# Cross-attention: the value products of two head groups share one PSUM bank fill and one evacuation, with the block exchange and VectorE order rescheduled to match

A Trainium2 kernel in raw Bass, reviewed for correctness before it was run.

## The reference

~~~python
import numpy as np
import jax
import jax.numpy as jnp
def _softmax(x, axis=-1):
    return jax.nn.softmax(x, axis=axis)
def _gelu(x):
    return jax.nn.gelu(x, approximate=True)
def _silu(x):
    return jax.nn.silu(x)
def _sigmoid(x):
    return jax.nn.sigmoid(x)
def _layernorm(x, axis=-1, eps=1e-05):
    m = jnp.mean(x, axis=axis, keepdims=True)
    v = jnp.var(x, axis=axis, keepdims=True)
    return (x - m) / jnp.sqrt(v + eps)
def _scatter_add(tgt, idx, src, axis=0):
    return tgt.at[idx].add(src)
def _segment_sum(src, seg, n):
    return jax.ops.segment_sum(src, seg, n)
kernel_name = 'mk_perceiver_d1_seqx_r2_e221ca'
def setup_inputs(seed: int=0):
    np.random.seed(seed)
    _w = jnp.asarray
    def _rec_inputs():
        import jax
        import jax.numpy as jnp
        _rk = jax.random.key(seed)
        x = -0.0003929 + 0.9999 * jax.random.normal(jax.random.fold_in(_rk, 1), (32, 64, 512), jnp.float32)
        _lenS = 64 - jax.random.randint(jax.random.fold_in(_rk, 7), (32,), 0, max(1, 64 // 4) + 1, jnp.int32)
        _lenS2 = 512 - jax.random.randint(jax.random.fold_in(_rk, 8), (32,), 0, max(1, 512 // 4) + 1, jnp.int32)
        _ctx_768P = jax.random.normal(jax.random.fold_in(_rk, 11), (32, 16, 384), jnp.float32)
        _ctx_768c = jax.random.dirichlet(jax.random.fold_in(_rk, 511), 0.3 * jnp.ones((16,), jnp.float32), (32, 512))
        _ctx_768t = jnp.einsum('bsk,bkd->bsd', _ctx_768c, _ctx_768P)
        _ctx_768t = _ctx_768t * jax.lax.rsqrt(jnp.mean(jnp.square(_ctx_768t)) + 1e-12) * 0.953939
        ctx_768 = 0.00095986 + 0.999812 * (_ctx_768t + 0.3 * jax.random.normal(jax.random.fold_in(_rk, 611), (32, 512, 384), jnp.float32))
        _validS = jnp.arange(64)[None, :] < _lenS[:, None]
        _validS2 = jnp.arange(512)[None, :] < _lenS2[:, None]
        _causal = jnp.tril(jnp.ones((64, 64), dtype=bool))
        mask_BxS2_bf1 = jnp.ones((32, 512), dtype=bool)
        return (x, ctx_768, mask_BxS2_bf1)
    x, ctx_768, mask_BxS2_bf1 = _rec_inputs()
    def _L0_xattn_setup():
        import jax, jax.numpy as jnp
        import numpy as np
        DIM = 512
        CTX_DIM = 384
        HEADS = 16
        key = jax.random.key(seed)
        ks = jax.random.split(key, 7)
        B, N, M = (4, 2048, 128)
        x = jax.random.normal(ks[0], (B, N, DIM), dtype=jnp.float32)
        context = jax.random.normal(ks[1], (B, M, CTX_DIM), dtype=jnp.float32)
        context_mask = jnp.ones((B, M), dtype=bool)
        s_d = 1.0 / np.sqrt(DIM)
        s_c = 1.0 / np.sqrt(CTX_DIM)
        Wq = jax.random.normal(ks[2], (DIM, DIM), dtype=jnp.float32) * s_d
        Wk = jax.random.normal(ks[3], (CTX_DIM, DIM), dtype=jnp.float32) * s_c
        Wv = jax.random.normal(ks[4], (CTX_DIM, DIM), dtype=jnp.float32) * s_c
        Wo = jax.random.normal(ks[5], (DIM, DIM), dtype=jnp.float32) * s_d
        return {'x': x, 'context': context, 'context_mask': context_mask, 'Wq': Wq, 'Wk': Wk, 'Wv': Wv, 'Wo': Wo}
    _L0_xattn_all = _L0_xattn_setup()
    _L0_xattn_in = {k: v for k, v in _L0_xattn_all.items() if k in ('Wq', 'Wk', 'Wv', 'Wo')}
    del _L0_xattn_all
    def _L0_attn_setup():
        import jax, jax.numpy as jnp
        import numpy as np
        D_MODEL = 512
        NUM_HEADS = 16
        D_K = 512
        D_V = 512
        D_IN = 512
        THETA = 10000.0
        B, S = (2, 1024)
        def _rope(t, theta):
            hd = t.shape[-1]
            inv_freq = 1.0 / theta ** (jnp.arange(0, hd, 2, dtype=jnp.float32) / hd)
            pos = jnp.arange(t.shape[-2], dtype=jnp.float32)
            ang = pos[:, None] * inv_freq[None, :]
            cos, sin = (jnp.cos(ang), jnp.sin(ang))
            tp = t.reshape(t.shape[:-1] + (hd // 2, 2))
            t0, t1 = (tp[..., 0], tp[..., 1])
            out = jnp.stack([t0 * cos - t1 * sin, t0 * sin + t1 * cos], axis=-1)
            return out.reshape(t.shape)
        key = jax.random.key(seed)
        k1, k2, k3, k4, k5 = jax.random.split(key, 5)
        std_qkv = (2.0 / (D_IN + D_K)) ** 0.5
        std_o = (2.0 / (D_V + D_MODEL)) ** 0.5
        x = jax.random.normal(k1, (B, S, D_IN), jnp.float32)
        wq = jax.random.normal(k2, (D_IN, D_K), jnp.float32) * std_qkv
        wk = jax.random.normal(k3, (D_IN, D_K), jnp.float32) * std_qkv
        wv = jax.random.normal(k4, (D_IN, D_V), jnp.float32) * std_qkv
        wo = jax.random.normal(k5, (D_V, D_MODEL), jnp.float32) * std_o
        return {'x': x, 'wq': wq, 'wk': wk, 'wv': wv, 'wo': wo}
    _L0_attn_all = _L0_attn_setup()
    _L0_attn_in = {k: v for k, v in _L0_attn_all.items() if k in ('wq', 'wk', 'wv', 'wo')}
    del _L0_attn_all
    def _L0_ffn_setup():
        import jax, jax.numpy as jnp
        import numpy as np
        CAPACITY_FACTOR = 0.5
        key = jax.random.key(seed)
        ks = jax.random.split(key, 5)
        B, S, D, F = (4, 2048, 512, 2048)
        scale_in = 1.0 / np.sqrt(D)
        scale_ff = 1.0 / np.sqrt(F)
        return {'hidden_states': jax.random.normal(ks[0], (B, S, D), dtype=jnp.float32), 'w_router': jax.random.normal(ks[1], (D,), dtype=jnp.float32) * scale_in, 'W1': jax.random.normal(ks[2], (D, F), dtype=jnp.float32) * scale_in, 'b1': jnp.zeros((F,), dtype=jnp.float32), 'W2': jax.random.normal(ks[3], (F, D), dtype=jnp.float32) * scale_ff, 'b2': jnp.zeros((D,), dtype=jnp.float32)}
    _L0_ffn_all = _L0_ffn_setup()
    _L0_ffn_in = {k: v for k, v in _L0_ffn_all.items() if k in ('w_router', 'W1', 'b1', 'W2', 'b2')}
    del _L0_ffn_all
    return {'x': x, 'ctx_768': ctx_768, 'mask_BxS2_bf1': mask_BxS2_bf1, 'L0_xattn_Wq': _L0_xattn_in['Wq'], 'L0_xattn_Wk': _L0_xattn_in['Wk'], 'L0_xattn_Wv': _L0_xattn_in['Wv'], 'L0_xattn_Wo': _L0_xattn_in['Wo'], 'L0_attn_wq': _L0_attn_in['wq'], 'L0_attn_wk': _L0_attn_in['wk'], 'L0_attn_wv': _L0_attn_in['wv'], 'L0_attn_wo': _L0_attn_in['wo'], 'L0_ffn_w_router': _L0_ffn_in['w_router'], 'L0_ffn_W1': _L0_ffn_in['W1'], 'L0_ffn_b1': _L0_ffn_in['b1'], 'L0_ffn_W2': _L0_ffn_in['W2'], 'L0_ffn_b2': _L0_ffn_in['b2']}
def reference(x, ctx_768, mask_BxS2_bf1, L0_xattn_Wq, L0_xattn_Wk, L0_xattn_Wv, L0_xattn_Wo, L0_attn_wq, L0_attn_wk, L0_attn_wv, L0_attn_wo, L0_ffn_w_router, L0_ffn_W1, L0_ffn_b1, L0_ffn_W2, L0_ffn_b2):
    import jax
    import jax.numpy as jnp
    def _L0_xattn_ref(x, context, context_mask, Wq, Wk, Wv, Wo):
        import jax, jax.numpy as jnp
        import numpy as np
        DIM = 512
        CTX_DIM = 384
        HEADS = 16
        B, N, _ = x.shape
        M = context.shape[1]
        hd = DIM // HEADS
        scale = hd ** (-0.5)
        q = (x @ Wq).reshape(B, N, HEADS, hd).transpose(0, 2, 1, 3)
        k = (context @ Wk).reshape(B, M, HEADS, hd).transpose(0, 2, 1, 3)
        v = (context @ Wv).reshape(B, M, HEADS, hd).transpose(0, 2, 1, 3)
        scores = jnp.einsum('bhid,bhjd->bhij', q, k) * scale
        max_neg = -jnp.finfo(scores.dtype).max
        scores = jnp.where(context_mask[:, None, None, :], scores, max_neg)
        attn = jax.nn.softmax(scores, axis=-1)
        out = jnp.einsum('bhij,bhjd->bhid', attn, v)
        out = out.transpose(0, 2, 1, 3).reshape(B, N, DIM)
        return out @ Wo
    def _L0_attn_ref(x, wq, wk, wv, wo):
        import jax, jax.numpy as jnp
        import numpy as np
        D_MODEL = 512
        NUM_HEADS = 16
        D_K = 512
        D_V = 512
        D_IN = 512
        THETA = 10000.0
        B, S = (2, 1024)
        def _rope(t, theta):
            hd = t.shape[-1]
            inv_freq = 1.0 / theta ** (jnp.arange(0, hd, 2, dtype=jnp.float32) / hd)
            pos = jnp.arange(t.shape[-2], dtype=jnp.float32)
            ang = pos[:, None] * inv_freq[None, :]
            cos, sin = (jnp.cos(ang), jnp.sin(ang))
            tp = t.reshape(t.shape[:-1] + (hd // 2, 2))
            t0, t1 = (tp[..., 0], tp[..., 1])
            out = jnp.stack([t0 * cos - t1 * sin, t0 * sin + t1 * cos], axis=-1)
            return out.reshape(t.shape)
        b, s, _ = x.shape
        hd = D_K // NUM_HEADS
        hdv = D_V // NUM_HEADS
        q = jnp.einsum('bsd,de->bse', x, wq).reshape(b, s, NUM_HEADS, hd).transpose(2, 0, 1, 3)
        k = jnp.einsum('bsd,de->bse', x, wk).reshape(b, s, NUM_HEADS, hd).transpose(2, 0, 1, 3)
        v = jnp.einsum('bsd,de->bse', x, wv).reshape(b, s, NUM_HEADS, hdv).transpose(2, 0, 1, 3)
        q = _rope(q, THETA)
        k = _rope(k, THETA)
        scale = 1.0 / jnp.sqrt(jnp.asarray(hd, jnp.float32))
        scores = jnp.einsum('hbqd,hbkd->hbqk', q, k) * scale
        causal = jnp.tril(jnp.ones((s, s), dtype=bool))
        scores = jnp.where(causal, scores, -jnp.inf)
        attn = jax.nn.softmax(scores, axis=-1)
        o = jnp.einsum('hbqk,hbkd->hbqd', attn, v)
        o = o.transpose(1, 2, 0, 3).reshape(b, s, D_V)
        return jnp.einsum('bsd,de->bse', o, wo)
    def _L0_ffn_ref(hidden_states, w_router, W1, b1, W2, b2):
        import jax, jax.numpy as jnp
        import numpy as np
        CAPACITY_FACTOR = 0.5
        B, S, D = hidden_states.shape
        k = int(S * CAPACITY_FACTOR)
        scores = jnp.einsum('bsd,d->bs', hidden_states, w_router)
        top_scores, top_idx = jax.lax.top_k(scores, k)
        weights = jax.nn.sigmoid(top_scores)
        selected = jnp.take_along_axis(hidden_states, top_idx[:, :, None], axis=1)
        h = jax.nn.gelu(jnp.einsum('bkd,df->bkf', selected, W1) + b1)
        processed = jnp.einsum('bkf,fd->bkd', h, W2) + b2
        update = weights[:, :, None] * processed
        def scatter_one(xb, ib, ub):
            return xb.at[ib].add(ub)
        output = jax.vmap(scatter_one)(hidden_states, top_idx, update)
        return output
    x = x + _L0_xattn_ref(_layernorm(x, axis=-1), ctx_768, mask_BxS2_bf1, L0_xattn_Wq, L0_xattn_Wk, L0_xattn_Wv, L0_xattn_Wo)
    x = x + _L0_attn_ref(_layernorm(x, axis=-1), L0_attn_wq, L0_attn_wk, L0_attn_wv, L0_attn_wo)
    x = x + _L0_ffn_ref(_layernorm(x, axis=-1), L0_ffn_w_router, L0_ffn_W1, L0_ffn_b1, L0_ffn_W2, L0_ffn_b2)
    return x
_drawn_inputs = setup_inputs
def setup_inputs(seed=0):
    import zlib
    import numpy as np
    out = dict(_drawn_inputs(seed))
    spreads = {'L0_ffn_b1': (0.0, 0.571), 'L0_ffn_b2': (0.0, 0.398)}
    factors = {}
    for name, (base, spread) in spreads.items():
        noise = np.random.default_rng([zlib.crc32(name.encode()), seed]).standard_normal(out[name].shape)
        drawn = base * np.exp(spread * noise) if base else spread * noise
        out[name] = jnp.asarray(drawn.astype(out[name].dtype))
    for name, factor in factors.items():
        out[name] = (out[name] * factor).astype(out[name].dtype)
    return out
~~~

## The kernel before

This version passed the check below.

Parts that the change does not touch are left out, as marked.

~~~python
from contextlib import ExitStack
import numpy as np
import concourse.bass as bass
from concourse import mybir
F32 = mybir.dt.float32
F32R = mybir.dt.float32r
U8 = mybir.dt.uint8
U32 = mybir.dt.uint32
ALU = mybir.AluOpType
ACT = mybir.ActivationFunctionType
AX_X = mybir.AxisListType.X
P = 128
HEADS = 16
BIG = 1.0e30
LN_EPS = 1e-5
class Map:
    def __init__(self, nc, start):
        self.nc, self.at = nc, (start + 63) // 64 * 64
    def __call__(self, name, shape, dt):
        size = 1 if dt == U8 else 4
        for n in shape[1:]:
            size *= n
# ... lines 23 to 25 left out
def perceiver_layer(nc, x, ctxT, mask, wq, wk, wv, wo, aq, ak, av, ao, router, w1, b1, w2, b2,
                    cos_tab, sin_tab, causal, same_in, before_in, fold_in, slot_in, row_in, out):
    B, SQ, D = x.shape
    _, C, SK = ctxT.shape
    HD = D // HEADS
    DT, CT, KT = D // P, C // P, SK // P
    G = B * SQ // P
    BPG = P // SQ
    CH = 4
    NCH = G // CH
    PAIRS = HEADS // 2
    SCALE = float(HD) ** -0.5
# ... lines 38 to 41 left out
    with stack:
        def sem(name):
            return stack.enter_context(nc.semaphore(name))
# ... lines 45 to 47 left out
        psum = stack.enter_context(nc.psum_tensor("psum", [P, 8, 512], F32))
        bank = [psum[:, i, :] for i in range(8)]
        def at_least(eng, sem, value):
            if not isinstance(value, int) or value > 0:
                eng.wait_ge(sem, value)
        always = Map(nc, nc.sbuf_base)
# ... lines 54 to 92 left out
        LATER = 3 * 4 * DT * D
# ... lines 94 to 101 left out
        PT = m("PT", [P, 4, KT, P], F32)
        OT_h, OT_l = m("OT_h", [P, DT, BPG, SQ], F32R), m("OT_l", [P, DT, BPG, SQ], F32R)
        PT_end = m.at
        ctx_b = m("ctx_b", [P, 2, CT, SK], F32R)
# ... lines 106 to 119 left out
        blocks = [m("blocks0", [P, 4, 4, KT, HD], F32),
                  Map(nc, ctx_at + 2 * 4 * DT * D)("blocks1", [P, 4, 4, KT, HD], F32)]
        turned = [Map(nc, pt_at)("turned0", [P, 4, 4, KT, HD], F32),
                  Map(nc, kk_at + 2 * 4 * DT * D)("turned1", [P, 4, 4, KT, HD], F32)]
        assert ctx_at + LATER <= ctx_end
# ... lines 125 to 129 left out
        s_mb = sem("p2_mb")
        s_S, s_KV, s_T, s_PV, s_Wo = sem("p2_S"), sem("p2_KV"), sem("p2_T"), sem("p2_PV"), sem("p2_Wo")
        s_mx, s_ex, s_ri, s_pn = sem("p2_mx"), sem("p2_ex"), sem("p2_ri"), sem("p2_pn")
        s_Pt, s_Ke, s_Ve = sem("p2_Pt"), sem("p2_Ke"), sem("p2_Ve")
        s_bl = sem("p2_blocks")
        s_ex4 = [sem(f"p2_turned{q}") for q in range(4)]
        s_Oh, s_Ol = sem("p2_Oh"), sem("p2_Ol")
        s_x1 = sem("p2_x1")
        T_bank, PV_bank, KV_bank, S_bank, Wo_bank = bank[0], bank[1], bank[2:4], bank[4:8], bank[4]
        PRODUCTS = 3
        HALVES = 2
        GPT = BPG * HALVES
        GROUPS = G * GPT
        SLOTS = 4 * GROUPS
        ITEMS = 4 * GROUPS
        OWN = GPT * (G - 1)
        LAST_GROUP = G - 1, GPT - 1
        def item_of(q, m):
            b, a = q // HALVES % BPG, q % HALVES
            t = 2 + m % 2 if a == 0 else m % 2
            return "KKVV"[m], t, b if a == 0 else 1 - b
        def item_place(q, m):
            kind, t, par = item_of(q, m)
            return KT_sb[:, t, :] if kind == "K" else V_sb[:, par, t, :]
        def pe_item(pe, g, q, m, parts=range(CT)):
            kind, t, par = item_of(q, m)
            i = GPT * g + q
            y = ctx_b if par else ctx_a
            if 0 in parts:
                if q % HALVES and m == 0:
                    pe.wait_ge(s_cx, 2 * (BPG * g + q // HALVES + 2))
                if m >= 2:
                    pe.wait_ge(s_Ke, 2 * i + 1 + m)
                elif not (isinstance(i, int) and i < 0):
                    pe.wait_ge(s_Ve, 2 * i + 1 + m)
            for c in parts:
                if kind == "K":
                    ops = [(w[:, c, t * P:(t + 1) * P], y[:, e, c, :]) for w, e in ((wk_h, 0), (wk_l, 0), (wk_h, 1))]
                else:
                    ops = [(y[:, e, c, t * P:(t + 1) * P], w[:, c, :]) for w, e in ((wv_h, 0), (wv_l, 0), (wv_h, 1))]
                for n, (stat, mov) in enumerate(ops):
                    ins = pe.matmul(KV_bank[m % 2], stat, mov, start=(c == 0 and n == 0),
                                    stop=(c == CT - 1 and n == PRODUCTS - 1))
            if CT - 1 in parts:
                ins.then_inc(s_KV, 1)
        def pe_scores(pe, g, q, first, last=False):
            i, b, a = GPT * g + q, q // HALVES, q % HALVES
            if a == 0:
                pe.wait_ge(s_qb, BPG * g + b + 1)
            pe.wait_ge(s_Ke, 2 * i + 2)
            if not (first and q == 0):
                pe.wait_ge(s_mx, 4 * i)
            if q == 2 and last:
                pe.wait_ge(s_x1, g + 1)
            for c in range(2):
                for r in range(4):
                    rows = slice(r * HD, (r + 1) * HD)
                    ins = pe.matmul(S_bank[r][c * SQ:(c + 1) * SQ, :], q_b[rows, b, 2 * a + c, :],
                                    KT_sb[rows, 2 * a + c, :], start=True, stop=True, tile_position=(r * HD, c * SQ))
            ins.then_inc(s_S, 1)
        def value_products(pe, z, source, place):
            b, a = z // HALVES, z % HALVES
            for c in range(2):
                for kt in range(KT):
                    for r in range(4):
                        h = (2 * a + c) * P + r * HD
                        ins = pe.matmul(place[r * HD:(r + 1) * HD, c * SQ:(c + 1) * SQ], V_sb[:, b, kt, h:h + HD],
                                        source(c, kt, r), start=(kt == 0), stop=(kt == KT - 1),
                                        tile_position=(0, r * HD))
            ins.then_inc(s_PV, 1)
        def pe_values(pe, g, q, place=PV_bank):
            i, z = GPT * g + q, (q - 1) % GPT
            pe.wait_ge(s_Pt, 4 * (i - OWN))
            if z % HALVES == 0:
                pe.wait_ge(s_Ve, 2 * i + 2)
            pe.wait_ge(s_Ol, i - 1)
            value_products(pe, z, lambda c, kt, r: PT[:, r, kt, c * SQ:(c + 1) * SQ], place)
        def pe_exchanged_values(pe, g, q, first=False):
            i, z = GPT * g + q, (q - 2) % GPT
            pe.wait_ge(s_ex4[z], 256 * (g + 1 if q >= 2 else g))
            if not (first and q == 2):
                pe.wait_ge(s_Ol, i - 2)
            value_products(pe, z, lambda c, kt, r: turned[z % 2][:, 2 * c:2 * c + 2, r, kt, :], PV_bank)
        def pe_turn(pe, g, q, r):
            i = GPT * g + q
            pe.wait_ge(s_pn, 4 * i + r + 1)
            if i > OWN or r > 0:
                pe.wait_ge(s_Pt, 4 * (i - OWN) + r)
            for kt in range(KT):
                ins = pe.transpose(T_bank[:, kt * P:(kt + 1) * P], prob[:, r, kt * P:(kt + 1) * P], ident[:])
            ins.then_inc(s_T, 1)
        def pe_outputs(pe, g, place=Wo_bank):
            pe.wait_ge(s_Ol, GPT * g)
            if place is Wo_bank:
                pe.wait_ge(s_mx, 4 * (GPT * g + 1) + 1)
            elif place is T_bank:
                pe.wait_ge(s_x1, g)
            else:
                pe.wait_ge(s_mx, 4 * GPT * g)
            for n in range(DT):
                for i, (o, w) in enumerate(((OT_h, wo_h), (OT_l, wo_h), (OT_h, wo_l))):
                    ins = pe.matmul(place, o[:, n, :, :].rearrange("p a b -> p (a b)"), w[:, n, :],
                                    start=(n == 0 and i == 0), stop=(n == DT - 1 and i == PRODUCTS - 1))
            ins.then_inc(s_Wo, 1)
        def pe_group(pe, g, q, first=False):
            pe_scores(pe, g, q, first)
            if not (first and q < 2):
                pe_exchanged_values(pe, g, q, first)
            pe_item(pe, g, q, 0)
            pe_item(pe, g, q, 1)
            if q == 1 and not first:
                pe_outputs(pe, g, T_bank)
            pe_item(pe, g, q, 2)
            pe_item(pe, g, q, 3)
        def pe_last_group(pe, g, q, fill=None, filled=None):
            pe_scores(pe, g, q, False, last=True)
            if q < 2:
                pe_exchanged_values(pe, g, q)
            else:
                pe_values(pe, g, q)
            pe_item(pe, g, q, 0)
            if fill:
                fill()
            pe_item(pe, g, q, 1)
            if q == 1:
                pe_outputs(pe, g)
                pe_values(pe, g, q)
            if filled:
                pe.wait_ge(*filled)
            pe_turn(pe, g, q, 0)
            pe_item(pe, g, q, 2, (0, 1))
            pe_turn(pe, g, q, 1)
            pe_item(pe, g, q, 2, (2,))
            pe_item(pe, g, q, 3, (0,))
            pe_turn(pe, g, q, 2)
            pe_item(pe, g, q, 3, (1, 2))
            pe_turn(pe, g, q, 3)
        def act_exp(act, g, q, r):
            s = 4 * (GPT * g + q) + r
            act.wait_ge(s_mx, s + 1)
            act.activation(prob[:, r, :], prob[:, r, :], ACT.Exp, bias=nmx[:, r:r + 1], scale=-1.0,
                           accum_out=rsum[:, r:r + 1]).then_inc(s_ex, 1)
        def act_norm(act, g, q, r):
            s = 4 * (GPT * g + q) + r
            act.wait_ge(s_ri, s + 1)
            act.activation(prob[:, r, :], prob[:, r, :], ACT.Copy, scale=rinv[:, r:r + 1]).then_inc(s_pn, 1)
        def act_turn(act, g, q, r):
            i = GPT * g + q
            act.wait_ge(s_T, 4 * (i - OWN) + r + 1)
            if r == 0:
                act.wait_ge(s_PV, i if i > OWN else OWN - 1)
            act.activation(PT[:, r, :, :].rearrange("p k n -> p (k n)"), T_bank, ACT.Copy).then_inc(s_Pt, 1)
        def outputs_part(x, z):
            b, a = z // HALVES, z % HALVES
            return x[:, 2 * a:2 * a + 2, b, :]
        def act_outputs(act, g, q, lag, first=False, place=PV_bank):
            z = (q - lag) % GPT
            act.wait_ge(s_PV, GPT * g + q - lag + 1)
            if z == 0 and not first:
                act.wait_ge(s_Wo, g)
            act.activation(outputs_part(OT_h, z), place[:, 0:2 * SQ].rearrange("p (c n) -> p c n", c=2),
                           ACT.Copy).then_inc(s_Oh, 1)
        def act_item(act, g, q, m):
            act.wait_ge(s_KV, 4 * (GPT * g + q) + 5 + m)
            act.activation(item_place(q, m), KV_bank[m % 2], ACT.Copy).then_inc(s_Ve, 1)
        def act_group(act, g, q, first=False):
            act_exp(act, g, q, 0)
            act_exp(act, g, q, 1)
            if not (first and q < 2):
                act_outputs(act, g, q, 2, first)
            act_norm(act, g, q, 0)
            act_exp(act, g, q, 2)
            act_norm(act, g, q, 1)
            act_exp(act, g, q, 3)
            act_norm(act, g, q, 2)
            act_norm(act, g, q, 3)
            act_item(act, g, q, 2)
            act_item(act, g, q, 3)
            act_exchange(act, g, q, first)
        def act_last_group(act, g, q, fill=None, turn_sooner=False, between_turns=None):
            act_exp(act, g, q, 0)
            act_exp(act, g, q, 1)
            act_outputs(act, g, q, 2 if q < 2 else 1)
            act_norm(act, g, q, 0)
            act_exp(act, g, q, 2)
            if fill:
                fill()
            act_norm(act, g, q, 1)
            if q == 1:
                act_outputs(act, g, q, 1)
            if turn_sooner:
                act_turn(act, g, q, 0)
                act_exp(act, g, q, 3)
            else:
                act_exp(act, g, q, 3)
                act_turn(act, g, q, 0)
            act_norm(act, g, q, 2)
            act_turn(act, g, q, 1)
            act_norm(act, g, q, 3)
            act_turn(act, g, q, 2)
            if between_turns:
                between_turns()
            act_turn(act, g, q, 3)
        def dve_max(dve, g, q, r, first=False, last=False):
            i, b = GPT * g + q, q // HALVES
            if r == 0:
                dve.wait_ge(s_S, i + 1)
                if not (first and q == 0) and not (last and q > 0):
                    dve.wait_ge(s_bl, 4 * i)
                if q % HALVES == 0:
                    dve.wait_ge(s_mb, BPG * g + b + 1)
                settle(dve)
            dve.tensor_tensor_reduce(prob[:, r, :], S_bank[r], mbias[:, b, :], 1.0,
                                     3.0e38, ALU.add, ALU.min, nmx[:, r:r + 1]).then_inc(s_mx, 1)
        def dve_inverse(dve, g, q, r):
            dve.wait_ge(s_ex, 4 * (GPT * g + q) + r + 1)
            dve.reciprocal(rinv[:, r:r + 1], rsum[:, r:r + 1]).then_inc(s_ri, 1)
        def dve_outputs(dve, g, q, lag, place=PV_bank):
            z = (q - lag) % GPT
            dve.wait_ge(s_Oh, GPT * g + q - lag + 1)
            dve.tensor_tensor(outputs_part(OT_l, z), place[:, 0:2 * SQ].rearrange("p (c n) -> p c n", c=2),
                              outputs_part(OT_h, z).bitcast(F32), ALU.subtract).then_inc(s_Ol, 1)
        def dve_item(dve, g, q, m):
            dve.wait_ge(s_KV, 4 * (GPT * g + q) + 5 + m)
            dve.tensor_copy(item_place(q, m), KV_bank[m % 2]).then_inc(s_Ke if m < 2 else s_Ve, 1)
        def dve_blocks(dve, g, q, r, first=False):
            i = GPT * g + q
            dve.wait_ge(s_pn, 4 * i + r + 1)
            if r == 0 and not (first and q < 2):
                dve.wait_ge(s_PV, i - 1)
            dve.transpose(blocks[q % 2][:, :, r, :, :].rearrange("p g k n -> p k g n"),
                          prob[:, r, :].rearrange("p (k g n) -> p k g n", g=4, n=HD)).then_inc(s_bl, 1)
        def dve_add(dve, g, place=Wo_bank):
            dve.wait_ge(s_Wo, g)
            dve.wait_ge(s_xr, g * 16)
            dve.tensor_tensor(tok[:, bass.ds(g - 1, 1), :], place.rearrange("p (a n) -> p a n", a=1),
                              xres[:], ALU.add).then_inc(s_x1, 1)
        def dve_group(dve, g, q, first=False):
            dve_max(dve, g, q, 0, first)
            dve_max(dve, g, q, 1)
            dve_max(dve, g, q, 2)
            dve_inverse(dve, g, q, 0)
            dve_max(dve, g, q, 3)
            dve_inverse(dve, g, q, 1)
            if not (first and q < 2):
                dve_outputs(dve, g, q, 2)
            dve_blocks(dve, g, q, 0, first)
            dve_item(dve, g, q, 0)
            dve_inverse(dve, g, q, 2)
            dve_blocks(dve, g, q, 1)
            dve_inverse(dve, g, q, 3)
            dve_item(dve, g, q, 1)
            dve_blocks(dve, g, q, 2)
            dve_blocks(dve, g, q, 3)
            if q == 1 and not first:
                dve_add(dve, g, T_bank)
            if q == 2 and not first:
                dve_stats(dve, g)
        def dve_last_group(dve, g, q, fill=None):
            dve_max(dve, g, q, 0, last=True)
            dve_max(dve, g, q, 1)
            dve_max(dve, g, q, 2)
            dve_inverse(dve, g, q, 0)
            dve_max(dve, g, q, 3)
            dve_inverse(dve, g, q, 1)
            dve_outputs(dve, g, q, 2 if q < 2 else 1)
            dve_item(dve, g, q, 0)
            dve_inverse(dve, g, q, 2)
            if fill:
                fill()
            dve_item(dve, g, q, 1)
            dve_inverse(dve, g, q, 3)
            if q == 1:
                dve_add(dve, g)
                dve_outputs(dve, g, q, 1)
            dve_item(dve, g, q, 2)
            if q == 2:
                dve_stats(dve, g)
            dve_item(dve, g, q, 3)
        def dve_stats(dve, g):
            dve.wait_ge(s_x1, g + 1)
            settle(dve)
            dve.bn_stats(st1[:], tok[:, bass.ds(g - 1, 1), :].rearrange("p a n -> p (a n)")).then_inc(s3_st, 1)
            dve.wait_ge(s3_st, g)
            settle(dve)
            dve.bn_aggr(mv1[:, 0, :], st1[:]).then_inc(s3_ag, 1)
            dve.wait_ge(s3_ag, g)
            dve.tensor_reduce(mv3[:, bass.ds(g - 1, 1), :].rearrange("p a n -> p (a n)"),
                              mv1[:].rearrange("p a n -> p n a"), AX_X, ALU.max).then_inc(s3_mv, 1)
        def shifts(dve, tiles, count):
            dve.wait_ge(s3_sd, count)
            dve.reciprocal(rs3[:, tiles], rs3[:, tiles]).then_inc(s3_rs, 1)
            dve.wait_ge(s3_rs, count)
            dve.scalar_tensor_tensor(out=sh3[:, tiles], in0=mv3[:, tiles, 0], scalar=-1.0, in1=rs3[:, tiles],
                                     op0=ALU.mult, op1=ALU.mult).then_inc(s3_cu, 1)
        def layer_norm(act, t):
            act.wait_ge(s3_cu, 1 if isinstance(t, int) and t < G - 2 else 2)
# ... lines 427 to 439 left out
        def sp_exchange(sp, g, q, first):
# ... lines 441 to 443 left out
            if not (first and q < 2):
                sp.wait_ge(s_PV, i - 1)
            settle(sp)
            for e in range(4):
                for f in range(4):
                    if (e, f) not in BY_SCALAR:
                        move_block(sp, q, e, f).then_inc(s_ex4[q], 16)
        BY_SCALAR = ((3, 2), (3, 3))
        def move_block(eng, q, e, f):
            return eng.dma_start(turned[q % 2][f * HD:(f + 1) * HD, e].rearrange("p r k n -> p (r k n)"),
                                 blocks[q % 2][e * HD:(e + 1) * HD, f].rearrange("p r k n -> p (r k n)"))
        def act_exchange(act, g, q, first):
            i = GPT * g + q
            act.wait_ge(s_bl, 4 * i + 4)
            settle(act)
            if not (first and q < 2):
                act.wait_ge(s_PV, i - 1)
            settle(act)
            for e, f in BY_SCALAR:
                move_block(act, q, e, f).then_inc(s_ex4[q], 16)
        def sp_tokens(sp, g, first):
            if not first:
# ... lines 466 to 468 left out
        def sp_tile(sp, g, first, last):
            if last:
                sp.wait_ge(s_PV, OWN)
                sp.dma_start(vw_r[:], av.rearrange("(t p) n -> p t n", p=P)).then_inc(s3_w[2], 16)
                sp_tokens(sp, g, first)
                return
            sp_context(sp, g, 2, False)
            if first:
                sp.dma_start(qw_r[:], aq.rearrange("(t p) n -> p t n", p=P)).then_inc(s3_w[0], 16)
                sp.dma_start(kw_r[:], ak.rearrange("(t p) n -> p t n", p=P)).then_inc(s3_w[1], 16)
            sp_exchange(sp, g, 0, first)
            sp_exchange(sp, g, 1, first)
            sp_context(sp, g, 3, False)
            sp_exchange(sp, g, 2, first)
            sp_tokens(sp, g, first)
            sp_exchange(sp, g, 3, first)
        def pool_ctx(pool, g, b, first):
# ... lines 486 to 493 left out
            settle(pool)
            pool.tensor_tensor(y[:, 1], ctx_r[:], y[:, 0].bitcast(F32), ALU.subtract).then_inc(s_cx, 1)
        def pool_q(pool, g, b, first):
            n = g * BPG + b
            if not (first and b < 2):
                pool.wait_ge(s_S, HALVES * (n - 1))
            qt = tok[:, bass.ds(g + b // BPG, 1), :].rearrange("p a (n b q) -> p (a n) b q", n=DT, b=BPG)
            settle(pool)
# ... lines 502 to 512 left out
        def pool_rest(pool, h, l, r, done):
            pool.wait_ge(s3_wp, done)
            for k in range(DT):
                pool.tensor_tensor(l[:, k], r[:, k], h[:, k].bitcast(F32), ALU.subtract).then_inc(s3_wp, 1)
        def pool_tile(pool, g, first=False, last=False):
            for b in range(1, 2 if last else 3):
                pool_ctx(pool, g, b, first)
                pool_mask(pool, g, b, first)
                pool_q(pool, g, b, first)
        def tiles(eng, tile):
            tile(0, True, False)
            with eng.Fori(1, G - 1) as g:
                tile(g, False, False)
            tile(G - 1, False, True)
        m = Map(nc, ctx_at)
        qw_h = m("aq_h", [P, DT, D], F32R)
# ... lines 529 to 562 left out
        def pool_start(pool):
# ... lines 564 to 568 left out
            def split(i, r, h, l):
                pool.wait_ge(s_wkv[i], 16)
                pool.tensor_scalar(h[:], r[:], 1.0, None, ALU.mult).then_inc(s_pw, 1)
                pool.wait_ge(s_pw, 2 * i + 1)
                pool.tensor_tensor(l[:], r[:], h[:].bitcast(F32), ALU.subtract).then_inc(s_pw, 1)
                pool.wait_ge(s_pw, 2 * i + 2)
            for k in range(DT):
                pool.wait_ge(s_wh, k + 1)
                pool.tensor_tensor(wq_l[:, k, :], wq_r[:, k, :], wq_h[:, k, :].bitcast(F32),
                                   ALU.subtract).then_inc(s_wl, 1)
                pool.wait_ge(s_wl, k + 1)
            split(0, wk_r, wk_h, wk_l)
# ... lines 581 to 587 left out
        def dve_start(dve):
# ... lines 589 to 607 left out
            def low(c, k):
                dve.wait_ge(s_hi, DT * c + k + 1)
                dve.tensor_tensor(xnT_l[:, k, :], bank[k][:], xnT_h[:, k, :].bitcast(F32),
                                  ALU.subtract).then_inc(s_lo, 1)
            statistics(0)
            statistics(1)
# ... lines 614 to 632 left out
        def act_start(act):
# ... lines 634 to 644 left out
            def high(c, k):
                act.wait_ge(s_tr, DT * c + k + 1)
                if c >= 1:
                    if k < DT - 1:
                        act.wait_ge(s_q, (DT - 1) * (c - 1) + k + 1)
                    else:
                        act.wait_ge(s_qm, DT * c)
                act.activation(xnT_h[:, k, :], bank[k][:], ACT.Copy).then_inc(s_hi, 1)
            def weight(k):
                act.wait_ge(s_w[k], 16)
                act.activation(wq_h[:, k, :], wq_r[:, k, :], ACT.Copy).then_inc(s_wh, 1)
            act.wait_ge(s_eps, 1)
            act.activation(warm, epsb[:], ACT.Sqrt, bias=epsb[:])
# ... lines 658 to 667 left out
            for c in range(NCH):
# ... lines 669 to 673 left out
                for mt in range(DT):
                    act.wait_ge(s_qm, DT * c + mt + 1)
                    act.activation(
                        tok[:, c * CH:(c + 1) * CH, mt * P:(mt + 1) * P],
                        bank[4 + mt][:].rearrange("p (t n) -> p t n", t=CH), ACT.Copy,
                        scale=-SCALE).then_inc(s_qe, 1)
                if c + 1 < NCH:
# ... lines 681 to 684 left out
        def pe_start(pe):
# ... lines 686 to 692 left out
            def first_products(k):
                pe.wait_ge(s_wh, k + 1)
                pe.wait_ge(s_hi, k + 1)
                for mt in range(DT):
                    pe.matmul(bank[4 + mt][:], wq_h[:, k, mt * P:(mt + 1) * P], xnT_h[:, k, :],
                              start=(k == 0), stop=False)
                pe.wait_ge(s_lo, k + 1)
                for mt in range(DT):
                    pe.matmul(bank[4 + mt][:], wq_h[:, k, mt * P:(mt + 1) * P], xnT_l[:, k, :], start=False, stop=False)
                pe.wait_ge(s_wl, k + 1)
                for mt in range(DT):
                    ins = pe.matmul(bank[4 + mt][:], wq_l[:, k, mt * P:(mt + 1) * P], xnT_h[:, k, :],
                                    start=False, stop=(k == DT - 1))
                    if k == DT - 1:
                        ins.then_inc(s_qm, 1)
# ... lines 708 to 743 left out
        def sp_cross(sp):
            tiles(sp, lambda g, first, last: sp_tile(sp, g, first, last))
            sp.wait_ge(s_cx, 2 * B)
            sp.dma_start(rope[:, 0, :], cos_tab).then_inc(s3_c, 16)
# ... lines 748 to 753 left out
        def pool_cross(pool):
            tiles(pool, lambda g, first, last: pool_tile(pool, g, first, last))
            pool.wait_ge(s3_w[0], 16)
            pool.wait_ge(s_ex4[2], 256 * (G - 1))
            pool_split(pool, qw_h, qw_l, qw_r)
            pool_rest(pool, qw_h, qw_l, qw_r, DT)
            pool.wait_ge(s3_w[1], 16)
            pool.wait_ge(s_ex4[3], 256 * (G - 1))
            pool_split(pool, kw_h, kw_l, kw_r)
            pool.wait_ge(s_KV, ITEMS - 8)
# ... lines 764 to 767 left out
        def pe_cross(pe):
# ... lines 769 to 782 left out
            END = G - 1, GPT - 1
            pe.wait_ge(s_Ve, 2 * GROUPS - 1)
            pe_x(pe, 1, bank[2])
            pe_scores(pe, *END, False)
            pe_values(pe, *END)
            pe.wait_ge(s3_wp, 4 * DT)
# ... lines 789 to 805 left out
            pe.wait_ge(s3_wp, 6 * DT)
            pe.wait_ge(s_Ol, GROUPS - 1)
            project_values(pe, bank[1], 0).then_inc(s3_V, 1)
            pe_outputs(pe, G, bank[6])
        def act_cross(act):
# ... lines 811 to 837 left out
            act_x(act, 3, 3, bank[7])
            act_outputs(act, G, 0, 1, place=bank[4])
        def dve_cross(dve):
            def first_tokens():
                dve_x(dve, 0, 0, T_bank)
            def tile(g, first, last):
                for q in range(GPT - 1 if last else GPT):
                    fill = None
                    if last and q == 1:
                        fill = lambda: shifts(dve, slice(0, G - 2), 1)
                    if last and q == 2:
                        fill = first_tokens
# ... lines 850 to 854 left out
            for m in range(4):
                dve_item(dve, 0, -1, m)
            tiles(dve, tile)
            END = G - 1, GPT - 1
            dve_x(dve, 1, 1, bank[2])
            for r in range(3):
                dve_max(dve, *END, r, last=True)
            dve_inverse(dve, *END, 0)
            dve_max(dve, *END, 3)
            dve_inverse(dve, *END, 1)
            dve_outputs(dve, *END, 1)
            dve_inverse(dve, *END, 2)
            dve_inverse(dve, *END, 3)
            dve.wait_ge(s3_c, 16 * (2 + BPG))
            rotate_low(dve, -2)
# ... lines 870 to 873 left out
            dve_x(dve, 3, 3, bank[7])
            dve_outputs(dve, G, 0, 1, bank[4])
            dve_add(dve, G, bank[6])
            dve_stats(dve, G)
        KEEP = SQ // 2
        FF = w1.shape[0]
        ST = B * KEEP // P
# ... lines 881 to 938 left out
        def has(t):
            return not isinstance(t, int) or 0 <= t < G
        def one_tile(t):
            return tok[:, bass.ds(t, 1), :].rearrange("p a n -> p (a n)")
# ... lines 943 to 975 left out
        TURNED = G - 3
# ... lines 977 to 1118 left out
        def act_x(act, t, ph, place):
            act.wait_ge(s3_XT, t + 1)
            at_least(act, s3_V, t - 3)
            act.activation(x_part(x3_h, ph), place, ACT.Copy).then_inc(s3_xh, 1)
        def act_exponential(act, t, par):
            act.wait_ge(s3_su, t + 1)
            s_ = sm[:, par].rearrange("p a b c d -> p (a b c d)")
            act.activation(s_, s_, ACT.Exp).then_inc(s3_ex, 1)
        def act3(act, t, ph):
            par = ph % 2
            copy = lambda o, i: act.activation(o, i, ACT.Copy)
            if isinstance(t, int) and t == G - 2:
                act_exponential(act, t - 1, 1 - par)
# ... lines 1132 to 1158 left out
            if isinstance(t, int) and t == 0:
                act.wait_ge(s3_w[3], 16)
                act.wait_ge(s_Wo, G)
                copy(ow_h[:], ow_r[:]).then_inc(s3_wa, 1)
                act.wait_ge(s3_mv, G)
# ... lines 1164 to 1176 left out
        SWAP = [i ^ 1 for i in range(32)]
        by_position = lambda x: x.rearrange("p (u q) -> p u q", q=SQ)
        UNIT = 2 * 2 * BPG
        def rotate(dve, place, h, rotated):
# ... lines 1181 to 1226 left out
        FIRST, MIDDLE, REST = slice(0, 2 * CH), slice(2 * CH, 3 * CH), slice(3 * CH, G)
        def dve_x(dve, t, ph, place):
            dve.wait_ge(s3_xh, t + 1)
            dve.tensor_tensor(x_part(x3_l, ph), place, x_part(x3_h, ph).bitcast(F32), ALU.subtract).then_inc(s3_xl, 1)
        def dve_mask(dve, par):
            return dve.scalar_tensor_tensor(out=sm[:, par].rearrange("p r l b k -> p r (l b k)"),
# ... lines 1233 to 1235 left out
        def dve_o(dve, tile, buf, first_bank=0):
            src, high, low = o_block(buf, first_bank)
            dve.wait_ge(s3_oa, tile + 1)
            dve.tensor_tensor(low, src, high.bitcast(F32), ALU.subtract).then_inc(s3_od, 1)
        def dve_sum(dve, t, par):
            dve.wait_ge(s3_ex, t + 1)
# ... lines 1242 to 1271 left out
        def dve3(dve, t, ph):
# ... lines 1273 to 1281 left out
            if t == 2:
                dve.wait_ge(s3_wa, 1)
                dve.tensor_tensor(ow_l[:], ow_r[:], ow_h[:].bitcast(F32), ALU.subtract).then_inc(s3_wd, 1)
            if scores_sooner and has(t - 1):
                dve_squares(dve, t - 1, 1 - par)
# ... lines 1287 to 1323 left out
        def pool_subtract(pool, t, par):
# ... lines 1325 to 1327 left out
            pool.tensor_tensor(s_, s_, mx3[:].rearrange("p (u a) -> p u a", a=1).broadcast_to([P, HEADS, SQ]),
                               ALU.subtract).then_inc(s3_su, 1)
        def pool3(pool, t, ph):
            par = ph % 2
# ... lines 1332 to 1352 left out
        KB = 1024
        SLOT_OF = (3, 0, 1, 2)
        XN = len(SLOT_OF)
# ... lines 1356 to 1366 left out
        DEEP = 4
# ... lines 1368 to 1392 left out
        SC = ST // 4
        TPC = G // SC
# ... lines 1395 to 1403 left out
        EARLY = 2
        STAGED = 3
        STAGES = ((0, 0), (0, 1), (1, 0), (1, 1), (2, 0), (0, 2), (2, 1), (1, 2), (0, 3), (2, 2), (1, 3), (2, 3))
# ... lines 1407 to 1438 left out
        def split_high(act, n, e):
            act.wait_ge(s5_w[e], 32 * (n // DEEP + 1) if isinstance(n, int) else (n - e) * (32 // DEEP) + 32)
            at_least(act, s5_Y, n - DEEP + 1)
            act.activation(w_h[:, e], w_r[e][:], ACT.Copy).then_inc(s5_wh, 1)
        def split_low(pool, n, e):
            pool.wait_ge(s5_wh, n + 1)
            settle(pool)
            pool.tensor_tensor(w_l[:, e], w_r[e][:], w_h[:, e].bitcast(F32), ALU.subtract).then_inc(s5_wl, 1)
        def ffn_tiles(eng, step, after):
            for q in range(SC):
# ... lines 1449 to 1456 left out
        BANKS_OF = [(1, 3, 4, 5), (7, 2, 3, 5), (2, 3, 2, 3), (2, 3, 2, 3)]
# ... lines 1458 to 1487 left out
        def dve_one_hot(dve, c, tiles):
# ... lines 1489 to 1491 left out
            for t in tiles:
                n = CH * c + t
                dve.tensor_scalar(oh[:, c % 2, t, :], slot_no[:, t % 2, :], r1[:, n:n + 1], r2[:, n:n + 1],
                                  ALU.subtract, ALU.is_equal).then_inc(s4_oh, 1)
        def dve_low(dve, c, h):
            dve.wait_ge(s4_gh, 2 * c + h + 1)
            at = slice((2 * c + h) * P, (2 * c + h + 1) * P)
            dve.tensor_tensor(xs_l[:, :, at], bank4(c, 1 + h).rearrange("p (k n) -> p k n", k=DT),
                              xs_h[:, :, at].bitcast(F32), ALU.subtract).then_inc(s4_gl, 1)
        def act_normalize(act, c, tiles=range(CH)):
            for t in tiles:
# ... lines 1503 to 1505 left out
        def act_high(act, c, h):
            act.wait_ge(s4_G, 2 * c + h + 1)
            at = slice((2 * c + h) * P, (2 * c + h + 1) * P)
            act.activation(xs_h[:, :, at], bank4(c, 1 + h).rearrange("p (k n) -> p k n", k=DT),
                           ACT.Copy).then_inc(s4_gh, 1)
        def dve_slots(dve, c):
            dve.wait_ge(s4_T, c + 1)
# ... lines 1513 to 1545 left out
        LAST = G - 1
        PAR = LAST % 2
# ... lines 1548 to 1588 left out
        def act_end(act):
            copy = lambda o, i: act.activation(o, i, ACT.Copy)
            act.wait_ge(s3_V, G)
            act.wait_ge(s3_PV, LAST - 1)
# ... lines 1593 to 1651 left out
        with nc.Block() as block:
# ... lines 1653 to 1732 left out
            def _(dve):
# ... lines 1734 to 1736 left out
                dve_end(dve)
                between = {0: lambda: (dve_scores(dve, 2), dve_deviations(dve, REST, 2)),
                           1: lambda: dve_rank(dve, 2),
                           3: lambda: (dve_low(dve, 2, 0), dve_low(dve, 2, 1), dve_slots(dve, 2)),
                           FF - 4: lambda: dve_scores(dve, 3),
                           FF - 3: lambda: dve_rank(dve, 3),
                           FF - 1: lambda: (dve_low(dve, 3, 0), dve_low(dve, 3, 1), dve_slots(dve, 3))}
                def weigh_kept(q, i):
                    j = 4 * q + i
# ... lines 1746 to 1749 left out
                def split(f, n, e, q):
# ... lines 1751 to 1758 left out
                    dve.wait_ge(s5_gh, n + 1)
                    dve.tensor_tensor(low, hid[:, e, :], high.bitcast(F32), ALU.subtract).then_inc(s5_gl, 1)
                    if isinstance(n, int) and n in between:
                        between[n]()
# ... lines 1763 to 1765 left out
                def update(q):
                    for i in range(4):
                        j = 4 * q + i
                        if i < 3 or q == SC - 1:
                            dve.wait_ge(s5_Yt, 3 * q + i + 1)
                        else:
# ... lines 1772 to 1811 left out
            def _(pe):
# ... lines 1813 to 1815 left out
                pe_end(pe)
                between = {0: lambda: (pe.wait_ge(s4_oc, 2), pe.wait_ge(s3_x, G)),
                           1: lambda: pe_spread(pe, 2),
                           2: lambda: (pe_gather(pe, 2, 0), pe_gather(pe, 2, 1)),
# ... lines 1820 to 1868 left out
_INS = ["x", "ctx_768", "mask_BxS2_bf1", "L0_xattn_Wq", "L0_xattn_Wk", "L0_xattn_Wv", "L0_xattn_Wo",
        "L0_attn_wq", "L0_attn_wk", "L0_attn_wv", "L0_attn_wo", "L0_ffn_w_router", "L0_ffn_W1", "L0_ffn_b1",
        "L0_ffn_W2", "L0_ffn_b2"]
def constants(tokens, queries, hd, theta=10000.0):
# ... lines 1873 to 1881 left out
    by_feature = lambda x: np.tile(x.T, (P // hd, 1)).astype(np.float32)
# ... lines 1883 to 1889 left out
def kernel(**inputs):
# ... lines 1891 to 1894 left out
    for name in _INS:
# ... lines 1896 to 1908 left out
        args.append(nc.dram_tensor(f"in_{name}", a.shape, mybir.dt.from_np(a.dtype), kind="ExternalInput").ap())
    for name, a in constants(inputs["x"].shape[0] * inputs["x"].shape[1], inputs["x"].shape[1],
                             inputs["x"].shape[2] // HEADS).items():
        arrays[f"in_{name}"] = a
        args.append(nc.dram_tensor(f"in_{name}", a.shape, F32, kind="ExternalInput").ap())
    out = nc.dram_tensor("out", inputs["x"].shape, F32, kind="ExternalOutput").ap()
# ... lines 1915 to 1918 left out
~~~

## The change

In the steady tiles of the cross-attention, the value products now run once per two head groups, at the odd groups. They fill 256 columns of `PV_bank`, so ScalarE and VectorE each evacuate two groups with one instruction. The block transposes now wait for the exchange DMAs of the buffer they overwrite, instead of for the value products. ScalarE's share of the exchange moves to where its buffers are free, and VectorE takes the K items first in groups where TensorE has no value products. The last tile keeps its single-group path.

~~~diff
--- before.py
+++ after.py
@@ -186,8 +186,17 @@
                     rows = slice(r * HD, (r + 1) * HD)
                     ins = pe.matmul(S_bank[r][c * SQ:(c + 1) * SQ, :], q_b[rows, b, 2 * a + c, :],
                                     KT_sb[rows, 2 * a + c, :], start=True, stop=True, tile_position=(r * HD, c * SQ))
             ins.then_inc(s_S, 1)
+        def values_of_two(pe, g, q, first=False):
+            i, z = GPT * g + q, (q - 3) % GPT
+            for e in range(2):
+                pe.wait_ge(s_ex4[z + e], 256 * (g + 1 if q >= 2 else g))
+            if not (first and q == 3):
+                pe.wait_ge(s_Ol, i - 3)
+            for e in range(2):
+                value_products(pe, z + e, lambda c, kt, r: turned[e][:, 2 * c:2 * c + 2, r, kt, :],
+                               PV_bank[:, e * 2 * SQ:(e + 1) * 2 * SQ])
         def value_products(pe, z, source, place):
             b, a = z // HALVES, z % HALVES
             for c in range(2):
                 for kt in range(KT):
@@ -203,13 +212,12 @@
             if z % HALVES == 0:
                 pe.wait_ge(s_Ve, 2 * i + 2)
             pe.wait_ge(s_Ol, i - 1)
             value_products(pe, z, lambda c, kt, r: PT[:, r, kt, c * SQ:(c + 1) * SQ], place)
-        def pe_exchanged_values(pe, g, q, first=False):
+        def pe_exchanged_values(pe, g, q):
             i, z = GPT * g + q, (q - 2) % GPT
             pe.wait_ge(s_ex4[z], 256 * (g + 1 if q >= 2 else g))
-            if not (first and q == 2):
-                pe.wait_ge(s_Ol, i - 2)
+            pe.wait_ge(s_Ol, i - 2)
             value_products(pe, z, lambda c, kt, r: turned[z % 2][:, 2 * c:2 * c + 2, r, kt, :], PV_bank)
         def pe_turn(pe, g, q, r):
             i = GPT * g + q
             pe.wait_ge(s_pn, 4 * i + r + 1)
@@ -232,10 +240,10 @@
                                     start=(n == 0 and i == 0), stop=(n == DT - 1 and i == PRODUCTS - 1))
             ins.then_inc(s_Wo, 1)
         def pe_group(pe, g, q, first=False):
             pe_scores(pe, g, q, first)
-            if not (first and q < 2):
-                pe_exchanged_values(pe, g, q, first)
+            if q % 2 and not (first and q == 1):
+                values_of_two(pe, g, q, first)
             pe_item(pe, g, q, 0)
             pe_item(pe, g, q, 1)
             if q == 1 and not first:
                 pe_outputs(pe, g, T_bank)
@@ -281,12 +289,25 @@
             act.activation(PT[:, r, :, :].rearrange("p k n -> p (k n)"), T_bank, ACT.Copy).then_inc(s_Pt, 1)
         def outputs_part(x, z):
             b, a = z // HALVES, z % HALVES
             return x[:, 2 * a:2 * a + 2, b, :]
-        def act_outputs(act, g, q, lag, first=False, place=PV_bank):
+        def outputs_of_two(x, q):
+            return x[:, :, (q - 3) % GPT // HALVES, :]
+        def two_in_bank():
+            return PV_bank[:, 0:4 * SQ].rearrange("p (c n) -> p c n", c=4)
+        def act_outputs_of_two(act, g, q, first):
+            act.wait_ge(s_PV, GPT * g + q - 1)
+            if q == 3 and not first:
+                act.wait_ge(s_Wo, g)
+            act.activation(outputs_of_two(OT_h, q), two_in_bank(), ACT.Copy).then_inc(s_Oh, 2)
+        def dve_outputs_of_two(dve, g, q):
+            dve.wait_ge(s_Oh, GPT * g + q - 1)
+            dve.tensor_tensor(outputs_of_two(OT_l, q), two_in_bank(), outputs_of_two(OT_h, q).bitcast(F32),
+                              ALU.subtract).then_inc(s_Ol, 2)
+        def act_outputs(act, g, q, lag, place=PV_bank):
             z = (q - lag) % GPT
             act.wait_ge(s_PV, GPT * g + q - lag + 1)
-            if z == 0 and not first:
+            if z == 0:
                 act.wait_ge(s_Wo, g)
             act.activation(outputs_part(OT_h, z), place[:, 0:2 * SQ].rearrange("p (c n) -> p c n", c=2),
                            ACT.Copy).then_inc(s_Oh, 1)
         def act_item(act, g, q, m):
@@ -294,19 +315,21 @@
             act.activation(item_place(q, m), KV_bank[m % 2], ACT.Copy).then_inc(s_Ve, 1)
         def act_group(act, g, q, first=False):
             act_exp(act, g, q, 0)
             act_exp(act, g, q, 1)
-            if not (first and q < 2):
-                act_outputs(act, g, q, 2, first)
+            if q % 2 and not (first and q == 1):
+                act_outputs_of_two(act, g, q, first)
+                act_exchange(act, g, q - 1, first)
             act_norm(act, g, q, 0)
             act_exp(act, g, q, 2)
             act_norm(act, g, q, 1)
             act_exp(act, g, q, 3)
             act_norm(act, g, q, 2)
             act_norm(act, g, q, 3)
             act_item(act, g, q, 2)
             act_item(act, g, q, 3)
-            act_exchange(act, g, q, first)
+            if q % 2 or (first and q == 0):
+                act_exchange(act, g, q, first)
         def act_last_group(act, g, q, fill=None, turn_sooner=False, between_turns=None):
             act_exp(act, g, q, 0)
             act_exp(act, g, q, 1)
             act_outputs(act, g, q, 2 if q < 2 else 1)
@@ -355,9 +378,9 @@
         def dve_blocks(dve, g, q, r, first=False):
             i = GPT * g + q
             dve.wait_ge(s_pn, 4 * i + r + 1)
             if r == 0 and not (first and q < 2):
-                dve.wait_ge(s_PV, i - 1)
+                dve.wait_ge(s_ex4[(q - 2) % GPT], 256 * (g + 1 if q >= 2 else g))
             dve.transpose(blocks[q % 2][:, :, r, :, :].rearrange("p g k n -> p k g n"),
                           prob[:, r, :].rearrange("p (k g n) -> p k g n", g=4, n=HD)).then_inc(s_bl, 1)
         def dve_add(dve, g, place=Wo_bank):
             dve.wait_ge(s_Wo, g)
@@ -370,16 +393,24 @@
             dve_max(dve, g, q, 2)
             dve_inverse(dve, g, q, 0)
             dve_max(dve, g, q, 3)
             dve_inverse(dve, g, q, 1)
-            if not (first and q < 2):
-                dve_outputs(dve, g, q, 2)
-            dve_blocks(dve, g, q, 0, first)
-            dve_item(dve, g, q, 0)
-            dve_inverse(dve, g, q, 2)
-            dve_blocks(dve, g, q, 1)
-            dve_inverse(dve, g, q, 3)
-            dve_item(dve, g, q, 1)
+            if q % 2 and not (first and q == 1):
+                dve_outputs_of_two(dve, g, q)
+            if first or q % 2 == 0:
+                dve_item(dve, g, q, 0)
+                dve_blocks(dve, g, q, 0, first)
+                dve_inverse(dve, g, q, 2)
+                dve_item(dve, g, q, 1)
+                dve_inverse(dve, g, q, 3)
+                dve_blocks(dve, g, q, 1)
+            else:
+                dve_blocks(dve, g, q, 0, first)
+                dve_item(dve, g, q, 0)
+                dve_inverse(dve, g, q, 2)
+                dve_blocks(dve, g, q, 1)
+                dve_inverse(dve, g, q, 3)
+                dve_item(dve, g, q, 1)
             dve_blocks(dve, g, q, 2)
             dve_blocks(dve, g, q, 3)
             if q == 1 and not first:
                 dve_add(dve, g, T_bank)
~~~

## The check

The check is the build for the chip, then a run in the instruction-level simulator with its race detector on. The run must end, and the outputs must be finite and agree with the reference within bounds. The ways it can end:

A. it passes
B. a data race: two accesses to the same memory (SBUF, PSUM or DRAM) that nothing orders, a PSUM bank conflict among them
C. a semaphore race: a wait that different increments can meet, or an increment or clear that is not ordered with a wait and can change what the wait sees
D. deadlock or hang: instructions wait on each other for ever, whether the build finds the cycle, the simulator stops, or the run times out
E. NaN or inf turns up in an output or on the way
F. wrong values: finite, but they differ from the reference by more than the check allows
G. a read of memory that was never written or still holds another tile's data, or an access out of bounds
H. the build refuses the kernel: no space, an operand or instruction that the hardware rules do not allow, or a check of the builder such as low-precision accumulation
I. the chip stops the program with an error

## The review, before the run

Constants: G=16, BPG=2, GPT=4, DT=4, SQ=64; group index i=4g+q.

**Semaphore counts.** `values_of_two` runs at q=3 for z=0,1 of tile g, and at q=1 for z=2,3 of tile g-1.
- `s_PV` is 4g+2 after (g,3) and 4g after (g,1). `act_outputs_of_two` waits for `GPT * g + q - 1`, which is exactly these values.
- `s_Oh` and `s_Ol` rise by 2 to the same totals. The reuse wait `s_Ol, i - 3` is 4g-2 at q=1 and 4g at q=3, which is every product issued before.
- Handover: after (14,3) `s_Ol` is 58. Then `pe_exchanged_values` at (15,0) waits for 60-2=58, and (15,1) waits for 59, which the single-step `dve_outputs` supplies. `pe_outputs` waits for 4g, reached at (g,1).

**PV_bank.** The halves are columns 0–127 and 128–255. A start flag in the second half clears written-bits but not data, and the first half's accumulation is already closed. The old code did the same between c=0 and c=1. In `two_in_bank`, index 2e+c matches `outputs_part` with a=e. `outputs_of_two` picks b=1 at q=1 and b=0 at q=3. All 256 columns on all partitions are written before the read.

**turned.** Overwriting needs `s_PV >= i-1`. For q=0 this is 4g-1, now met at (g,1). For q=2 it is 4g+1, met at (g,3). Each value refers to the product that read the same parity, so the bound stays exact.

**blocks.** `dve_blocks` now waits for `s_ex4[(q - 2) % GPT]`. All 16 DMAs (14 from SP, 2 from ACT, 16 each) make 256 per tile, so the wait covers every read of that parity. The next increments of that semaphore need `s_bl` of group i+2, which VectorE produces later. No early increment can satisfy the wait.

**Exchange coverage on ACT.** Tile 0 issues 0 at q=0, 1 at q=1, and 2 and 3 at q=3. Later tiles issue 0 and 1 at q=1, and 2 and 3 at q=3. Each is issued exactly once.

**Deadlock.**
- Values at (g,1) need exchanges (g-1,2) and (g-1,3), both issued in the previous tile.
- Exchange (g,0) needs those values. `dve_blocks` at (g,2) needs exchange (g,0), and values at (g,3) need exchanges 0 and 1.
- ACT's (g,q-1) exchange sits after `act_outputs_of_two` and needs `s_bl` of an earlier VectorE group.
- SP's context load for b=3 is delayed, but it is first needed at (g+1,1). Tokens loaded after exchange 2 are first needed by `dve_add` at (g+1,1).
- In VectorE's item-first branch the items wait for TensorE items, which need `s_Ve` from the previous group. In tile 0, q=3, TensorE's wait is for exchanges 0 and 1, already issued. No cycle found.

**V_sb.** Batch 0 halves are overwritten by items at (g,3) and (g+1,0), batch 1 halves by items at (g+1,1) and (g+1,2). Each overwrite waits for `s_KV` of a TensorE item issued after the reading products. The written side is known through `s_Ve` waits in earlier `pe_item` calls.

**OT_h and OT_l.** The z=0,1 write waits for `s_Wo >= g`. The z=2,3 write is covered by the earlier wait at (g-1,3). VectorE follows through `s_Oh`.

**Lost ordering.** VectorE no longer waits for `s_PV` in `dve_blocks`. Its other writes (KT_sb, OT_l, prob) carry their own waits, and `dve_inverse` has already seen `s_ex` before the moved K items in tile 0.

**Signatures.** `first` is gone from `act_outputs` and `pe_exchanged_values`; the visible callers agree. Arithmetic is unchanged.

**Least trusted place.** `then_inc(s_Oh, 2)` and `then_inc(s_Ol, 2)` on compute instructions. The overview page of the Trainium skill names 1 as the compute increment, and no visible line used 2 before. If the builder refuses it, that is H. Otherwise the totals are right.

Chances: A 79, B 4, C 3, D 4, E 1, F 2, G 1, H 5, I 1.

Forecast: A

## The result

The version passed the check. It also gave the right result on a Trainium2 chip.

## Which parts matter

Each of these was run through the same check:

- the change without its part at lines 207 to 211 (from `def pe_exchanged_values(pe, g, q, first=False):`) of the kernel before: passed the check

## Why

The check passed, and the version gave the right result on a Trainium2 chip. What follows is by reading, with G=16, GPT=4, HD=32, SQ=64 and i=4g+q. No slip named below was run.

**The wait in `dve_blocks`.** A DMA may still be reading `blocks[q % 2]` when the next transpose wants it. The new line waits for `s_ex4[(q - 2) % GPT]`. Sixteen DMAs (14 from SP, 2 from ACT) add 16 each, so 256 per tile means that all of them have finished. The next exchange on that semaphore needs `s_bl` of group i+2, which comes later in VectorE's code. No foreign increment can fill the count.

Keeping the old `dve.wait_ge(s_PV, i - 1)` would have hung.
- At tile 0, q=2 it asks for `s_PV` ≥ 1. The first product now comes at q=3.
- In VectorE's code this wait precedes `dve_item(dve, g, q, 1)` of q=2.
- In TensorE's code `pe_item` with m=3 of q=2 precedes the products of q=3. It needs `s_Ke` ≥ 2·2+1+3 = 8, and that K item of q=2 supplies the eighth increment.
- So VectorE would wait for TensorE's product, and TensorE for VectorE's item.

**PV_bank fill.** The second product's `start` clears written-bits for the whole bank in each quadrant it writes, not the data (the Trainium skill, "PSUM — Partial Sum Buffer"). `value_products` finishes all kt for one c before the next c starts, and e=0 ends before e=1. No open group is cleared. Interleaving e inside the kt loop would have made the first product's kt=1 matmul overwrite its kt=0 part.

**PV_bank reuse.** The pair at (g,1) waits for `s_Ol` ≥ 4g-2, the count after the pair at (g-1,3). The pair at (g,3) waits for 4g. `then_inc(s_Oh, 2)` and `then_inc(s_Ol, 2)` keep these totals. An increment of 1 on `s_Ol` would have left tile 1's pair at q=1 waiting for 2 with only 1 present.

**Evacuation layout.** Column block 2e+c of `two_in_bank` goes to feature tile 2a+c with a=e. `(q - 3) % GPT // HALVES` gives batch 1 at q=1 and batch 0 at q=3. The late-bound `e` in the lambda is harmless, because `value_products` calls it inside the same trip.

**turned.** After tile 0's first two groups, exchange i waits for `s_PV` ≥ i-1. The product with that number is the last reader of the same parity. The count 4g-1 or 4g arrives at (g,1), and 4g+1 or 4g+2 at (g,3).

**ACT's exchange.** When `act_exchange(act, g, q - 1, first)` runs, its counts are already met. `act_exp` needed `s_mx`, which follows the previous group's blocks on VectorE, and `act_outputs_of_two` waited for `s_PV` ≥ i-1. Every exchange is issued once: tile 0 issues 0, 1, then 2 and 3 at q=3; tiles 1 to 14 issue pairs at q=1 and q=3.

**Handover.** After tile 14, `s_Ol` is 58, which is what `pe_exchanged_values` asks at (15,0).

**The part that was left out.** Without the edit to `pe_exchanged_values` the change also passed. The visible calls, in `pe_last_group`, leave `first` at False, so both forms emit the same wait. This shows only that the edit is a cleanup. No run isolates the new waits, the increments of 2 or the VectorE order.

## On a chip

This version also gave the right result on a Trainium2 chip, so the pass is not left resting on the simulator alone, though nothing shown gives the number of chip runs or the time saved. The exchange depends on DMA completion counts, and the Trainium skill's "DMA: Bandwidth & Descriptors" says that only the full count means all data has landed; the code waits for full multiples of 256.

## The review in hindsight

The forecast was right. The deciding steps were the running totals of `s_PV`, `s_Oh` and `s_Ol`, with the handover value 58, and the finding that the new `s_ex4` wait covers all sixteen DMAs of the exchange that last read the buffer, with no early increment.

The deadlock section leaves one path out. What it says of the item-first branch holds: that branch takes items 0 and 1, and these need `s_Ve` from the previous group. It does not follow items 2 and 3, which need `s_Ke` of the same group and stand between TensorE and the next pair of products. That path is why the `s_PV` wait in `dve_blocks` had to go. The review checks that dropping it loses no ordering, but not that keeping it would have closed a cycle.

The place named as least trusted, the increment of 2 on compute instructions, was a fair doubt: no visible line had used it. The build and both runs accepted it.

## What to carry to other kernels

When one instruction takes over the work of two, recount every semaphore at the points where waits read it, including the first trip and the handover to code that still counts by one. When producers move later in an engine's program, look for waits on their count in engines that must first feed that same program; such a wait may have to name a nearer event. In a shared PSUM bank on trn2, let one accumulation finish before another's start flag in the same quadrant.
